# Gated cross-attention, then two transformer layers with attention and gated GELU MLP

A Trainium2 kernel in raw Bass, and a series of changes to it. Each change is traced through the code, then its result is given.

The kernel runs cross-attention over 32 pairs, then two layers of self-attention over 32 tiles and a gated GELU MLP over 8 groups of four tiles. PE does the matmuls and transposes into eight PSUM banks, ACT does copies, Exp and Gelu, DVE does statistics, softmax steps and residuals, Pool does the reciprocal square roots and the low parts of split keys and weights, and the sync queue loads weights and stores the result. `att_loop` and `mlp_loop` unroll their first and last trips around a `Fori`, and `lead_in` starts the first MLP groups during the last attention trips. Counting semaphores in the dictionaries `A` and `M`, offset per layer by `need`, order the engines and guard each PSUM bank.

## The inputs

The reference program's inputs, by name, type and shape:

~~~text
x: float32 [64, 64, 128]
ctx_1024: float32 [64, 64, 128]
mask_BxS2_bk0: bool [64, 64]
g_xattn: float32 [1]
g_ffn: float32 [1]
L0_xattn_Wq: float32 [128, 1024]
L0_xattn_Wkv: float32 [128, 2048]
L0_xattn_Wout: float32 [1024, 128]
L0_xattn_bout: float32 [128]
L0_xattn_g_media: float32 [128]
L0_xattn_b_media: float32 [128]
L0_xattn_g_latent: float32 [128]
L0_xattn_b_latent: float32 [128]
L0_ffn_wqkv: float32 [2, 128, 1536]
L0_ffn_q_scale: float32 [2, 64]
L0_ffn_k_scale: float32 [2, 64]
L0_ffn_wo: float32 [2, 512, 128]
L0_ffn_ln_g: float32 [2, 128]
L0_ffn_ln_b: float32 [2, 128]
L0_ffn_w1: float32 [2, 128, 682]
L0_ffn_b1: float32 [2, 682]
L0_ffn_w2: float32 [2, 341, 128]
L0_ffn_b2: float32 [2, 128]
~~~

## The kernel

This version passes the check below. Parts that the changes do not touch are left out, as marked.

~~~python
import concourse.bass as bass
from concourse import mybir
from contextlib import ExitStack
fp32 = mybir.dt.float32
bf16 = mybir.dt.bfloat16
fp32r = mybir.dt.float32r
u8 = mybir.dt.uint8
ALU = mybir.AluOpType
ACT = mybir.ActivationFunctionType
AX = mybir.AxisListType
BATCH, SEQ, DIM = 64, 64, 128
P = 128
PAIRS = BATCH // 2
XH, DH = 16, 64
HPB = XH // 2
KEYS = 2 * SEQ
FH = 8
INNER = FH * DH
LAYERS = 2
HID = DIM * 4 * 2 // 3
HB = [(0, 128), (128, 128), (256, HID - 256)]
GROUP = 4
GROUPS = PAIRS // GROUP
EPS = 1e-5
NEG = -1e30
X_SCALE = DH ** -0.5
F_SCALE = 8.0
def valid(i, n):
    return not isinstance(i, int) or 0 <= i < n
def wait(eng, sem, value):
    if not isinstance(value, int) or value > 0:
        eng.wait_ge(sem, value)
def att_loop(eng, tile, base, n, lead_in):
    def need(sem, value):
        if not isinstance(value, int) or value > 0:
            eng.wait_ge(sem, base + value)
    for t in range(6):
        lead_in(need, t - n)
        tile(need, t, t % 2)
    with eng.Fori(3, n // 2 - 1) as k:
        tile(need, k * 2, 0)
        tile(need, k * 2 + 1, 1)
    for t in range(n - 2, n + 4):
        lead_in(need, t - n)
        tile(need, t, t % 2)
def mlp_need(eng, base, base3):
    def need(sem, value, triple=False):
        if not isinstance(value, int) or value > 0:
            eng.wait_ge(sem, (base3 if triple else base) + value)
    return need
def mlp_loop(eng, group, need, n):
    group(need, 0, 0)
    group(need, 1, 1)
    with eng.Fori(1, n // 2 - 1) as k:
        group(need, k * 2, 0)
        group(need, k * 2 + 1, 1)
    for g in range(n - 2, n + 1):
        group(need, g, g % 2)
# ... lines 59 to 75 left out
def build(nc, x, ctx_t, mask, g_x, g_f, wq, wkv, wout, bout, g_media, b_media, g_latent, b_latent,
# ... lines 77 to 80 left out
    with stack:
        stack.enter_context(nc.allow_non_contiguous_dma(reason="parameters that lie one to a partition"))
        def sb(name, shape, dt=fp32):
            return stack.enter_context(nc.sbuf_tensor(name, shape, dt))
        def sem(name):
            return stack.enter_context(nc.semaphore(name))
        NB = 2 * pairs
        XC = sb("XC", [P, BATCH, DIM])
        X1 = sb("X1", [P, pairs, DIM])
        Y = XC[:, 0:pairs, :]
        XS = XC[:, PAIRS:BATCH, :].rearrange("p (k a) d -> p k (a d)", k=4)
# ... lines 92 to 97 left out
        G = sb("G", [P, DIM])
# ... lines 99 to 105 left out
        ST = sb("ST", [P, 2, 2, 6])
        MX = sb("MX", [P, 2, 2, 2])
# ... lines 108 to 117 left out
        XN = sb("XN", [P, 2, 2, DIM])
        KN = sb("KN", [P, 2, 2, DIM])
        KXh = sb("KXh", [P, 2, 2, DIM], fp32r)
        KXl = sb("KXl", [P, 2, 2, DIM], fp32r)
        KT = sb("KT", [P, 2, 2, KEYS])
        QP = sb("QP", [P, 2, 2, XH, SEQ])
        YT = sb("YT", [P, 2, XH, 2, SEQ])
# ... lines 125 to 129 left out
        WT = YTf[:, 0:3 * XH * DH].rearrange("p (w c o) -> p w c o", w=3, o=DIM)
# ... lines 131 to 165 left out
        FT = YTf[:, 0:1024].rearrange("p (c n) -> p c n", n=P)
        V = sb("V", [P, 2, 2, 4, DH])
# ... lines 168 to 174 left out
        MV = sb("MV", [P, GROUP, 2])
# ... lines 176 to 184 left out
        bank = [stack.enter_context(nc.psum_tensor(f"bank{i}", [P, 512], fp32)) for i in range(8)]
# ... lines 186 to 201 left out
        N_CONST = 8
        FIRST = min(12, NB)
# ... lines 204 to 216 left out
        LW, MW = 5, 11
        RAW_FREE = 3 * PAIRS // 4
        @block.sync
        def _(sp):
            sp.dma_start(ident[:, :], ident_d).then_inc(s_id, 16)
            sp.dma_start(Wq[:, :], wq).then_inc(s_wq, 16)
            for i, r in enumerate((slice(0, FIRST), slice(FIRST, NB))):
                sp.dma_start(XC[0:SEQ, r, :], ctx_t[r].rearrange("b s d -> s b d")).then_inc(s_in[i], 16)
                sp.dma_start(XC[SEQ:P, r, :], x[r].rearrange("b s d -> s b d")).then_inc(s_in[i], 16)
                if i == 0:
                    sp.dma_start(Wkv[:, :], wkv).then_inc(s_wk, 16)
                    sp.dma_start(Wout[:, :, :], wout.rearrange("(c p) o -> p c o", p=P)).then_inc(s_wo_, 16)
            sp.dma_start(X1[:, :, :], x.rearrange("(t b) s d -> (b s) t d", b=2)).then_inc(s_xp, 16)
            def load_attention(lay):
                wl = wqkv[bass.ds(lay, 1)].rearrange("l p n -> (l p) n")
                sp.dma_start(Wraw, wl[:, 0:2 * INNER]).then_inc(s_lw, 16)
                sp.dma_start(Wqkv[:, :], wl[:, 2 * INNER:]).then_inc(s_lw, 16)
                sp.dma_start(Wo[:, :, :], wo[bass.ds(lay, 1)].rearrange("l (c p) o -> p (l c) o", p=P)).then_inc(s_lw, 16)
                sp.dma_start(qks[:, 0, :], q_scale[bass.ds(lay, 1), :].to_broadcast([P, DH])).then_inc(s_lw, 16)
                sp.dma_start(qks[:, 1, :], k_scale[bass.ds(lay, 1), :].to_broadcast([P, DH])).then_inc(s_lw, 16)
            def load_mlp(lay):
                sp.dma_start(W1raw, w1[bass.ds(lay, 1)].rearrange("l p n -> (l p) n")).then_inc(s_mw, 16)
                w2l = w2[bass.ds(lay, 1)].rearrange("l k o -> (l k) o")
                b1l = b1[bass.ds(lay, 1), :].rearrange("l k -> k l")
                for j, (h0, hn_) in enumerate(HB):
                    sp.dma_start(W2[0:hn_, j, :], w2l[h0:h0 + hn_, :]).then_inc(s_mw, 16)
                    sp.dma_start(b1a[0:hn_, j:j + 1], b1l[h0:h0 + hn_, :]).then_inc(s_mw, 16)
                    sp.dma_start(b1g[0:hn_, j:j + 1], b1l[HID + h0:HID + h0 + hn_, :]).then_inc(s_mw, 16)
                sp.dma_start(b2t[:, :], b2[bass.ds(lay, 1), :].to_broadcast([P, DIM])).then_inc(s_mw, 16)
            sp.wait_ge(s_XN, min(RAW_FREE, pairs))
            load_attention(0)
            sp.wait_ge(s_A, 1)
            load_mlp(0)
            with sp.Fori(1, LAYERS) as lay:
                sp.wait_ge(s_A, lay * 1 + 1)
                load_attention(lay)
                sp.wait_ge(s_M, lay * 1 + 1)
                sp.wait_ge(s_ready, lay * pairs + pairs)
                load_mlp(lay)
            stores = [(g, g + 2) for g in range(0, groups - 2, 2)] + [(groups - 2, groups - 1), (groups - 1, groups)]
            for g0, g1 in stores:
                if g1 < groups:
                    sp.wait_ge(s_fin, g1)
                else:
                    sp.wait_ge(s_fin_last, 1)
                r = slice(g0 * GROUP, g1 * GROUP)
                sp.dma_start(out.rearrange("(t b) s d -> (b s) t d", b=2)[:, r, :], Y[:, r, :]).then_inc(s_out, 16)
            sp.wait_ge(s_out, 16 * len(stores))
        s_S, s_max, s_sub, s_exp = sem("scores"), sem("maxima"), sem("shifted"), sem("exps")
        s_sum, s_rec, s_pn = sem("sums"), sem("reciprocals"), sem("probs_normalised")
        s_PT, s_PTe = sem("probs_transposed"), sem("probsT_in_sbuf")
        s_Y, s_Ye = sem("mixed_keys"), sem("mixed_keys_in_sbuf")
        s_xb, s_xg, s_xv, s_xr = sem("x_biased"), sem("x1_aggr"), sem("x1_var_eps"), sem("x1_rstd")
        s_Q, s_Qe = sem("queries"), sem("queries_in_sbuf")
        s_KG, s_KN = sem("keys_scaled"), sem("keys_ready")
        s_PTl = sem("probsT_split")
        s_st, s_ag, s_v1, s_r1 = sem("x_stats"), sem("x_aggr"), sem("x_var_eps"), sem("x_rstd")
        s_v2, s_r2, s_r3 = sem("x_var2"), sem("x_rstd2"), sem("x_rstd_product")
        s_KXh = sem("keys_high")
        s_KT, s_KTe, s_KX = sem("keys_transposed"), sem("keysT_in_sbuf"), sem("keys_copied")
        s_OUT, s_xa, s_x1 = sem("cross_out"), sem("cross_out_added"), sem("x1_ready")
        S_BANK, Q_BANK, PT_BANK, Y_BANK, OUT_BANK, KT_BANK = (0, 1), (2, 3), 4, 5, 6, 7
        STEPS = 4 * pairs
        label = {"yc": "copied", "h": "hT_psum", "he": "hT_sbuf", "hl": "hT_low_part", "qk": "qk_psum",
                 "qs": "qk_sbuf", "sqd": "squares", "ssd": "norms2", "cl": "norms2_clipped",
                 "rnd": "inv_norms", "qnd": "qk_normed", "rad": "cos_part", "rbd": "sin_part",
                 "ad": "qk_rotated", "v": "v_psum", "ve": "v_sbuf", "f": "qkT_psum", "fe": "qkT_sbuf",
                 "s": "f_scores", "m": "f_max", "sb": "f_shifted", "e": "f_exp", "su": "f_sum",
                 "r": "f_rec", "pn": "f_probs", "pt": "f_probsT_psum", "pte": "f_probsT_sbuf",
                 "o": "f_outT_psum", "ote": "f_outT_sbuf", "wo": "f_proj", "res": "f_residual"}
        A = {k: sem(v) for k, v in label.items()}
        mnames = {"h": "m_shifted", "bs": "m_stats", "ba": "m_aggr", "ve": "m_var_eps", "rs": "m_rstd",
                  "hn": "m_normed", "t": "m_normedT", "te": "m_normedT_sbuf", "a": "m_up", "g": "m_gelu",
                  "u": "m_gated", "d": "m_down", "res": "m_residual",
                  "nh": "m_high_part", "nl": "m_low_part"}
        M = {k: sem(v) for k, v in mnames.items()}
        @block.tensor
        def _(pe):
            pe.wait_ge(s_id, 16)
            pe.wait_ge(s_wq, 16)
            for g in range(6):
                if g == 2:
                    pe.wait_ge(s_wk, 16)
                for i in range(4):
# ... lines 301 to 305 left out
            for g in range(8):
# ... lines 307 to 315 left out
                for i in range(4):
# ... lines 317 to 321 left out
                    last = nc.tensor.matmul(bank[g][:, i * P:(i + 1) * P], l, rr, start=True, stop=True)
                last.then_inc(s_pb if isb else s_pa, 1)
            def keys_transposed(t, par):
                pe.wait_ge(s_KN, t + 1)
                wait(pe, s_KTe, t)
                for b in range(2):
                    last = nc.tensor.transpose(bank[KT_BANK][:, b * KEYS:(b + 1) * KEYS],
                                               KN[:, par, b, :], ident[:, :])
                last.then_inc(s_KT, 1)
            def queries(t, par, c):
                pe.wait_ge(s_KTe, t + 1)
                wait(pe, s_Qe, 4 * t + c - 1)
                for i in range(4):
                    last = nc.tensor.matmul(bank[Q_BANK[c % 2]][:, i * P:(i + 1) * P], Am[:, 4 * c + i, :],
                                            KT[:, par, :, SEQ:KEYS], start=True, stop=True)
                last.then_inc(s_Q, 1)
            def probs_transposed(n, uu):
                pe.wait_ge(s_pn, n + 1)
                wait(pe, s_PTl, n)
                for i in range(4):
                    last = nc.tensor.transpose(bank[PT_BANK][:, i * P:(i + 1) * P], Pr[:, uu, i, :], ident[:, :])
                last.then_inc(s_PT, 1)
            def scores(t, par, uu):
# ... lines 345 to 354 left out
                nc.tensor.matmul(sv, ones_row[:, :], m,
                                 start=False, stop=True, skip_group_check=True).then_inc(s_S, 1)
            def mixed(t, par, uu):
                n, b = 4 * t + uu, uu // 2
                pe.wait_ge(s_PTl, n + 1)
                pe.wait_ge(s_KX, t + 1)
                wait(pe, s_Ye, n)
                for k, (l, r) in enumerate(((KXh, PTh), (KXh, PTl), (KXl, PTh))):
                    last = nc.tensor.matmul(bank[Y_BANK][:, :], l[:, par, b, :], r[:, uu % 2, :],
                                            start=(k == 0), stop=(k == 2))
                last.then_inc(s_Y, 1)
            def cross_out(t, par, quarter):
                if quarter == 0:
                    pe.wait_ge(s_Ye, 4 * t + 4)
                    wait(pe, s_xa, t)
                for h in range(4 * quarter, 4 * quarter + 4):
                    last = nc.tensor.matmul(bank[OUT_BANK][:, 0:DIM], YT[:, par, h, :, :], Bm[:, h, :],
                                            start=(h == 0), stop=(h == XH - 1))
                if quarter == 3:
                    last.then_inc(s_OUT, 1)
            pe.wait_ge(s_aa, 2)
            pe.wait_ge(s_av, 2)
# ... lines 377 to 408 left out
            def att_tile(need, t, p):
                q = 1 - p
                if valid(t, pairs):
# ... lines 412 to 414 left out
                    nc.tensor.matmul(bank[2][64:P, 0:P], yc[:, p, 64:P], shift[:, :],
                                     start=True, stop=True).then_inc(A["h"], 1)
                if valid(t - 2, pairs):
                    j = t - 2
# ... lines 419 to 478 left out
                                bank[2][64 * e:64 * e + 64, b * 256:(b + 1) * 256].rearrange("p (c d) -> p c d", d=DH),
                                hT[:, q, 64 * b:64 * b + 64], wv[:, :, e, :], start=True, stop=True)
                    last.then_inc(A["v"], 1)
                if valid(t - 3, pairs):
                    j = t - 3
                    need(A["ote"], j + 1)
                    for c in range(4):
                        last = nc.tensor.matmul(bank[7][:, 0:DIM], OTf[:, c, :], Wo[:, c, :],
                                                start=(c == 0), stop=(c == 3))
                    last.then_inc(A["wo"], 1)
            def mlp_shifted(need, g):
                if valid(g, groups):
                    need(M["hn"], g)
                    ytile = Y[:, bass.ds(g * GROUP, GROUP), :]
                    hb = bank[0][:, :].rearrange("p (t d) -> p t d", t=GROUP)
                    nc.tensor.matmul(hb[:, :, 0:64], ident[:, :], ytile[:, :, 0:64], start=True, stop=False,
                                     skip_group_check=True)
                    nc.tensor.matmul(hb[:, :, 64:P], shift[:, :], ytile[:, :, 64:P],
                                     start=False, stop=True, skip_group_check=True).then_inc(M["h"], 1)
            def mlp_transposed(need, g):
                if valid(g, groups):
                    need(M["hn"], g + 1)
                    need(M["te"], g)
                    for k in range(GROUP):
                        last = nc.tensor.transpose(bank[1][:, k * P:(k + 1) * P], hn[:, k, :], ident[:, :])
                    last.then_inc(M["t"], 1)
            def mlp_group(need, g, p):
                if valid(g, groups):
                    need(M["nl"], g + 1)
                    for k, (h0, hw) in enumerate(HB):
                        need(M["u"], 3 * g + k - 2, True)
                        if k == 0:
                            need(M["res"], g - 1)
                        for o, bk in ((0, 2 + k), (HID, 5 + k)):
                            for m, (l, r) in enumerate(((W1h, nTh), (W1h, nTl), (W1l, nTh))):
                                last = nc.tensor.matmul(bank[bk][0:hw, :], l[:, o + h0:o + h0 + hw], r[:, :],
                                                        start=(m == 0), stop=(m == 2))
                        last.then_inc(M["a"], 1)
                mlp_transposed(need, g + 1)
                if valid(g - 1, groups):
                    j = g - 1
                    need(M["res"], j)
                    need(M["u"], 3 * min(g, groups - 1) + 1 if isinstance(g, int) else 3 * g + 1, True)
                    if isinstance(g, int) and g == groups:
                        need(M["u"], 3 * groups, True)
                    for k in range(GROUP):
                        for c, (h0, hw) in enumerate(HB):
                            last = nc.tensor.matmul(bank[2][:, k * DIM:(k + 1) * DIM],
                                                    u[0:hw, 1 - p, c, k * P:(k + 1) * P],
                                                    W2[0:hw, c, :], start=(c == 0), stop=(c == 2))
                    last.then_inc(M["d"], 1)
                mlp_shifted(need, g + 2)
            with pe.Fori(0, LAYERS) as lay:
                li = lay * pairs
                gi = lay * groups
                gi3 = lay * (3 * groups)
                pe.wait_ge(s_lw, lay * (16 * LW) + 16 * LW)
                pe.wait_ge(s_ws, lay * 2 + 2)
                pe.wait_ge(s_M, lay * 1 + 1)
                need = mlp_need(pe, gi, gi3)
                def lead_in(att_need, late):
                    if late == 0:
                        att_need(A["qs"], pairs)
                        mlp_shifted(need, 0)
                    if late == 2:
                        mlp_transposed(need, 0)
                        mlp_shifted(need, 1)
                att_loop(pe, att_tile, li, pairs, lead_in)
                pe.wait_ge(s_mw, lay * (16 * MW) + 16 * MW)
                pe.wait_ge(s_w1, lay * 2 + 2)
                pe.wait_ge(s_A, lay * 1 + 2)
                mlp_loop(pe, mlp_group, need, groups)
        @block.scalar
        def _(act):
            act.dma_start(mask_u8[:, :, :], mask[None, :, :]).then_inc(s_msk, 16)
            for dst, src in ((G[0:SEQ, :], g_media[None, :].to_broadcast([SEQ, DIM])),
                             (G[SEQ:P, :], g_latent[None, :].to_broadcast([SEQ, DIM])),
                             (Bt[0:SEQ, :], b_media[None, :].to_broadcast([SEQ, DIM])),
                             (Bt[SEQ:P, :], b_latent[None, :].to_broadcast([SEQ, DIM]))):
                act.dma_start(dst, src).then_inc(s_gb, 16)
            for dst, src in ((bout_t[:, :], bout[None, :].to_broadcast([P, DIM])),
                             (gates[:, 0:1], g_x[None, :].to_broadcast([P, 1])),
                             (gates[:, 1:2], g_f[None, :].to_broadcast([P, 1])),
# ... lines 562 to 567 left out
            for g in (0, 2, 4):
                act.wait_ge(s_tr, g + 1)
                act.activation(WT[:, g // 2, 0:4, :], bank[g][:, :], ACT.Copy).then_inc(s_wta, 1)
            for g in (0, 2):
                act.wait_ge(s_pa, g + 1)
                act.activation(Am[:, g // 2:8:2, :], bank[g][:, :], ACT.Copy).then_inc(s_aa, 1)
            for g in (0, 2):
                act.wait_ge(s_pb, g + 1)
                act.activation(Bm[:, g // 2:8:2, :], bank[4 + g][:, :], ACT.Copy).then_inc(s_ba, 1)
            act.wait_ge(s_ctab, 16 * N_CONST)
            act.activation(causal[:, :], hT[:, 0, 0:SEQ], ACT.Copy).then_inc(s_cb, 1)
            act.activation(identb[:, :], ident[:, :], ACT.Copy).then_inc(s_cb, 1)
            act.activation(tg[:, :], gates[:, :], ACT.Tanh).then_inc(s_tanh, 1)
            def keysT_out(t, par):
                act.wait_ge(s_KT, t + 1)
                wait(act, s_S, 4 * (t - 1))
                wait(act, s_Q, 4 * (t - 1))
                kb = bank[KT_BANK][:, 0:2 * KEYS]
                act.activation(KT[:, par, :, :], kb, ACT.Copy).then_inc(s_KTe, 1)
            def queries_out(t, par, c):
                act.wait_ge(s_Q, 4 * t + c + 1)
                wait(act, s_S, 4 * (t - 1))
                src = bank[Q_BANK[c % 2]][:, :].rearrange("p (h b q) -> p b h q", h=4, b=2)
                act.activation(QP[:, par, :, 4 * c:4 * c + 4, :], src, ACT.Copy).then_inc(s_Qe, 1)
            def probsT_out(n, uu):
                act.wait_ge(s_PT, n + 1)
                wait(act, s_Y, n - 1)
                act.activation(PTh[:, uu % 2, :], bank[PT_BANK][:, :], ACT.Copy).then_inc(s_PTe, 1)
            def keys_high(t, par):
                act.wait_ge(s_KN, t + 1)
                wait(act, s_Y, 4 * (t - 1))
                act.activation(KXh[:, par, :, :], KN[:, par, :, :], ACT.Copy).then_inc(s_KXh, 1)
            def exps(n, uu):
                act.wait_ge(s_sub, n + 1)
                act.activation(Pr[:, uu, :, :], Pr[:, uu, :, :], ACT.Exp, scale=X_SCALE).then_inc(s_exp, 1)
            def mixed_out(t, par, uu):
                b, half = uu // 2, uu % 2
                act.wait_ge(s_Y, 4 * t + uu + 1)
                wait(act, s_OUT, t - 1)
                src = bank[Y_BANK][:, :].rearrange("p (h q) -> p h q", q=SEQ)
                act.activation(YT[:, par, 8 * half:8 * half + 8, b, :], src, ACT.Copy).then_inc(s_Ye, 1)
            keysT_out(0, 0)
            for c in range(4):
# ... lines 611 to 635 left out
            act.wait_ge(s_lw, 16 * LW)
            act.activation(Wh[:, :], Wraw, ACT.Copy).then_inc(s_ws, 1)
            body(pairs)
            def att_tile(need, t, p):
                q = 1 - p
                if valid(t, pairs):
                    need(A["h"], t + 1)
                    need(A["v"], t - 1)
                    act.activation(hTh[:, p, :], bank[2][:, 0:P], ACT.Copy)
                    act.activation(hT[:, p, :], bank[2][:, 0:P], ACT.Copy).then_inc(A["he"], 1)
                if valid(t - 2, pairs):
                    j = t - 2
                    need(A["f"], j + 1)
                    need(A["s"], j)
                    act.activation(FT[:, 0:4, :], bank[3][:, :], ACT.Copy)
                    act.activation(FT[:, 4:8, :], bank[4][:, :], ACT.Copy).then_inc(A["fe"], 1)
                if valid(t, pairs):
                    need(A["qk"], t + 1)
# ... lines 654 to 656 left out
                if valid(t - 3, pairs):
                    j = t - 3
                    need(A["pt"], j + 1)
                    need(A["o"], j)
                    act.activation(PTf[:, :, :], bank[7][:, :], ACT.Copy).then_inc(A["pte"], 1)
                if valid(t, pairs):
                    need(A["qnd"], t - 1)
                    act.activation(qs[:, p, 0, :, :], bank[0][:, :], ACT.Copy)
                    act.activation(qs[:, p, 1, :, :], bank[1][:, :], ACT.Copy).then_inc(A["qs"], 1)
                if valid(t, pairs) and valid(t + 1, pairs):
                    if isinstance(t, int) and t == 0:
                        need(s_ready, pairs)
                    copy_tile(t + 1, 1 - p)
                if valid(t - 3, pairs):
# ... lines 671 to 673 left out
                    act.activation(OTf[0:64, :, :], bank[3][0:64, :], ACT.Copy)
                    act.activation(OTf[64:P, :, :], bank[4][64:P, :], ACT.Copy).then_inc(A["ote"], 1)
                if valid(t - 2, pairs):
                    j = t - 2
                    need(A["sb"], j + 1)
                    act.activation(Pf[:, p, :, :, :], Pf[:, p, :, :, :], ACT.Exp, scale=F_SCALE).then_inc(A["e"], 1)
                if valid(t - 1, pairs):
                    j = t - 1
                    need(A["v"], j + 1)
                    need(A["o"], j - 1)
                    act.activation(V[:, q, :, :, :], bank[2][:, :], ACT.Copy).then_inc(A["ve"], 1)
            def copy_tile(t, p):
                act.activation(yc[:, p, :], Y[:, bass.ds(t, 1), :].rearrange("p o d -> p (o d)"),
                               ACT.Copy).then_inc(A["yc"], 1)
            def mlp_transposed_out(need, g):
                if valid(g, groups):
                    need(M["t"], g + 1)
                    need(M["nl"], g)
                    act.activation(nT[:, :], bank[1][:, :], ACT.Identity, bias=lnb[:, 0:1],
                                   scale=lng[:, 0:1]).then_inc(M["te"], 1)
            def mlp_group(need, g, p):
                if valid(g, groups):
                    for k, (h0, hw) in enumerate(HB):
                        need(M["a"], 3 * g + k + 1, True)
                        need(M["u"], 3 * g + k - 2, True)
                        act.activation(ge[0:hw, k, :], bank[5 + k][0:hw, :], ACT.Gelu,
                                       bias=b1g[0:hw, k:k + 1]).then_inc(M["g"], 1)
                mlp_transposed_out(need, g + 1)
            def mlp_weights_high(lay):
                act.wait_ge(s_mw, lay * (16 * MW) + 16 * MW)
                act.activation(W1h[:, :], W1raw, ACT.Copy).then_inc(s_w1, 1)
            def layer(lay):
                need = mlp_need(act, lay * groups, lay * (3 * groups))
                def lead_in(att_need, late):
                    if late == -1:
                        mlp_weights_high(lay)
                    if late == 2:
                        act.wait_ge(s_rt, lay * 2 + 2)
                        mlp_transposed_out(need, 0)
                act.wait_ge(s_ready, lay * pairs + 1)
                copy_tile(0, 0)
                att_loop(act, att_tile, lay * pairs, pairs, lead_in)
                mlp_loop(act, mlp_group, need, groups)
            with act.Fori(0, LAYERS) as lay:
                layer(lay)
        @block.vector
        def _(dve):
            def row_stats(t, par):
                dve.bn_stats(ST[:, par, 0, :], XC[:, bass.ds(2 * t, 1), :])
                dve.bn_stats(ST[:, par, 1, :], XC[:, bass.ds(2 * t + 1, 1), :]).then_inc(s_st, 1)
                dve.wait_ge(s_st, t + 1)
                dve.memset(scratch[:, 5:6], 0.0)
                for b in range(2):
                    last = dve.bn_aggr(MX[:, par, b, :], ST[:, par, b, :])
                last.then_inc(s_ag, 1)
                dve.wait_ge(s_ag, t + 1)
                dve.tensor_scalar(V1[:, par, :], MX[:, par, :, 1], EPS, None, ALU.add).then_inc(s_v1, 1)
            def second_variance(t, par):
                dve.wait_ge(s_r1, t + 1)
                dve.tensor_tensor(V2[:, par, :], R1[:, par, :], R1[:, par, :], ALU.mult).then_inc(s_v2, 1)
                dve.wait_ge(s_v2, 3 * t + 1)
                dve.tensor_tensor(V2[:, par, :], V2[:, par, :], MX[:, par, :, 1], ALU.mult).then_inc(s_v2, 1)
                dve.wait_ge(s_v2, 3 * t + 2)
                dve.tensor_scalar(V2[:, par, :], V2[:, par, :], EPS, None, ALU.add).then_inc(s_v2, 1)
            def latents_rstd(t, par):
                dve.wait_ge(s_r2, t + 1)
                dve.tensor_tensor(R1[SEQ:P, par, :], R1[SEQ:P, par, :], R2[SEQ:P, par, :],
                                  ALU.mult).then_inc(s_r3, 1)
            def normalise(t, par):
                dve.wait_ge(s_r3, t + 1)
                wait(dve, s_KG, t - 1)
                for b in range(2):
                    bb = bass.ds(2 * t + b, 1)
                    last = dve.tensor_scalar(XN[:, par, b, :], XC[:, bb, :].rearrange("p o d -> p (o d)"),
                                             MX[:, par, b, 0:1], R1[:, par, b:b + 1], ALU.subtract, ALU.mult)
                last.then_inc(s_XN, 1)
            def softmax_first(n, uu):
                dve.wait_ge(s_S, n + 1)
                sv = bank[S_BANK[uu % 2]][:, :].rearrange("p (h k) -> p h k", h=4)
                dve.tensor_reduce(mx[:, uu, :], sv, AX.X, ALU.max).then_inc(s_max, 1)
                dve.wait_ge(s_max, n + 1)
                wait(dve, s_PT, n - 3)
                dve.tensor_tensor(Pr[:, uu, :, :], sv, mx[:, uu, :, None].to_broadcast([P, 4, KEYS]),
                                  ALU.subtract).then_inc(s_sub, 1)
            def softmax_second(n, uu):
                dve.wait_ge(s_exp, n + 1)
                dve.tensor_reduce(sm[:, uu, :], Pr[:, uu, :, :], AX.X, ALU.add).then_inc(s_sum, 1)
                dve.wait_ge(s_sum, n + 1)
                dve.reciprocal(rc[:, uu, :], sm[:, uu, :]).then_inc(s_rec, 1)
            def add_cross(t):
                dve.wait_ge(s_OUT, t + 1)
                dve.wait_ge(s_xb, t + 1)
                x1 = X1[:, bass.ds(t, 1), :].rearrange("p o d -> p (o d)")
                dve.scalar_tensor_tensor(x1, bank[OUT_BANK][:, 0:DIM], tg[:, 0:1], x1,
                                         ALU.mult, ALU.add).then_inc(s_xa, 1)
            def x1_stats(t):
                dve.wait_ge(s_xa, t + 1)
                dve.memset(scratch[:, 5:6], 0.0)
                dve.bn_stats(ST1[:, :], X1[:, bass.ds(t, 1), :]).then_inc(s_bn, 1)
                dve.wait_ge(s_bn, t + 1)
                dve.memset(scratch[:, 5:6], 0.0)
                dve.bn_aggr(MX1[:, :], ST1[:, :]).then_inc(s_xg, 1)
                dve.wait_ge(s_xg, t + 1)
                dve.tensor_scalar(VX1[:, :], MX1[:, 1:2], EPS, None, ALU.add).then_inc(s_xv, 1)
            def x1_normalise(t):
                dve.wait_ge(s_xr, t + 1)
                dve.tensor_scalar(Y[:, bass.ds(t, 1), :].rearrange("p o d -> p (o d)"),
                                  X1[:, bass.ds(t, 1), :].rearrange("p o d -> p (o d)"),
                                  MX1[:, 0:1], RX1[:, :], ALU.subtract, ALU.mult).then_inc(s_ready, 1)
            def probsT_split(n, uu):
                dve.wait_ge(s_PTe, n + 1)
                wait(dve, s_Y, n - 1)
                dve.tensor_tensor(PTl[:, uu % 2, :], bank[PT_BANK][:, :], PTh[:, uu % 2, :].bitcast(fp32),
                                  ALU.subtract).then_inc(s_PTl, 1)
# ... lines 788 to 810 left out
            def body(t0):
                for dt in range(2):
                    t = t0 + dt
                    par = dt
                    for uu in range(4):
# ... lines 816 to 823 left out
                        if uu == 3 and valid(t - 2, pairs):
                            add_cross(t - 2)
                            if isinstance(t, int) and t - 2 == pairs - 1:
                                dve.wait_ge(s_xa, pairs)
                                dve.memset(scratch[:, 2:3], 0.0).then_inc(s_M, 1)
                            x1_stats(t - 2)
                        if uu == 1 and valid(t - 3, pairs):
# ... lines 831 to 848 left out
            body(pairs + 2)
            dve.wait_ge(s_xa, pairs)
            dve.memset(scratch[:, 1:2], 0.0).then_inc(s_A, 1)
            def att_tile(need, t, p):
                q = 1 - p
# ... lines 854 to 858 left out
                if valid(t - 4, pairs):
                    j = t - 4
                    need(A["wo"], j + 1)
                    y = Y[:, bass.ds(t - 4, 1), :].rearrange("p o d -> p (o d)")
                    dve.tensor_tensor(y, bank[7][:, 0:DIM], y, ALU.add).then_inc(A["res"], 1)
                if valid(t - 1, pairs):
                    j = t - 1
# ... lines 866 to 903 left out
                if valid(t - 2, pairs):
# ... lines 905 to 908 left out
                    dve.reciprocal(fr[:, p, :, :], fs[:, p, :, :]).then_inc(A["r"], 1)
            def mlp_stats(need, g):
                if valid(g, groups):
                    need(M["h"], g + 1)
                    hb = bank[0][:, :].rearrange("p (t d) -> p t d", t=GROUP)
                    for k in range(GROUP):
                        last = dve.bn_stats(ST2[:, k, :], hb[:, k, :])
                    last.then_inc(M["bs"], 1)
                    need(M["bs"], g + 1)
                    dve.memset(scratch[:, 0:1], 0.0)
                    for k in range(GROUP):
                        last = dve.bn_aggr(MV[:, k, :], ST2[:, k, :])
                    last.then_inc(M["ba"], 1)
                    need(M["ba"], g + 1)
                    dve.tensor_scalar(ve[:, :], MV[:, :, 1], EPS, None, ALU.add).then_inc(M["ve"], 1)
            def mlp_normed(need, g):
                if valid(g, groups):
                    need(M["rs"], g + 1)
                    need(M["t"], g)
                    hb = bank[0][:, :].rearrange("p (t d) -> p t d", t=GROUP)
                    for k in range(GROUP):
                        last = dve.tensor_scalar(hn[:, k, :], hb[:, k, :], MV[:, k, 0:1], rs[:, k:k + 1],
                                                 ALU.subtract, ALU.mult)
                    last.then_inc(M["hn"], 1)
            def mlp_split(need, g):
                if valid(g, groups):
                    need(M["te"], g + 1)
                    need(M["a"], 3 * g, True)
                    dve.tensor_copy(nTh[:, :], nT[:, :]).then_inc(M["nh"], 1)
                    need(M["nh"], g + 1)
                    dve.tensor_tensor(nTl[:, :], nT[:, :], nTh[:, :].bitcast(fp32),
                                      ALU.subtract).then_inc(M["nl"], 1)
            def mlp_group(need, g, p):
                if valid(g, groups):
                    for k, (h0, hw) in enumerate(HB):
                        need(M["g"], 3 * g + k + 1, True)
                        need(M["d"], g - 1)
                        dve.scalar_tensor_tensor(u[0:hw, p, k, :], bank[2 + k][0:hw, :], b1a[0:hw, k:k + 1],
                                                 ge[0:hw, k, :], ALU.add, ALU.mult).then_inc(M["u"], 1)
                        if k == 0:
                            mlp_normed(need, g + 1)
                mlp_split(need, g + 1)
                if valid(g - 1, groups):
                    j = g - 1
                    need(M["d"], j + 1)
                    y = Y[:, bass.ds((g - 1) * GROUP, GROUP), :]
                    dve.tensor_tensor(y, bank[2][:, :].rearrange("p (t d) -> p t d", t=GROUP), y,
                                      ALU.add).then_inc(M["res"], 1)
                if valid(g - 1, groups):
                    need(M["res"], j + 1)
                    if isinstance(g, int) and g == groups:
                        dve.memset(scratch[:, 2:3], 0.0).then_inc(s_M, 1)
                    dve.tensor_tensor(y, y, b2t[:, None, :].to_broadcast([P, GROUP, DIM]), ALU.add).then_inc(s_ready, GROUP)
                mlp_stats(need, g + 2)
            with dve.Fori(0, LAYERS) as lay:
                li = lay * pairs
                gi = lay * groups
                gi3 = lay * (3 * groups)
                need = mlp_need(dve, gi, gi3)
                def lead_in(att_need, late):
                    if late == 1 - pairs:
                        dve.wait_ge(s_lw, lay * (16 * LW) + 16 * LW)
                        dve.tensor_tensor(RT1[:, :, :], rot[:, 0:2, :], qks[:, :, :], ALU.mult)
                        for o, s_ in ((0, 32), (32, 0)):
                            last = dve.tensor_tensor(RT2[:, :, o:o + 32], rot[:, 2:4, o:o + 32], qks[:, :, s_:s_ + 32], ALU.mult)
                        last.then_inc(s_rt, 1)
                        dve.wait_ge(s_rt, lay * 2 + 1)
                        dve.wait_ge(s_pm, 2)
                        dve.wait_ge(s_M, lay * 1 + 1)
                        dve.memset(scratch[:, 3:4], 0.0)
                        dve.tensor_copy(lng[:, :], lnp[:, bass.ds(lay, 1)])
                        dve.tensor_copy(lnb[:, :], lnp[:, bass.ds(lay + LAYERS, 1)]).then_inc(s_rt, 1)
                    if late == 0:
                        mlp_stats(need, 0)
                    if late == 1:
                        mlp_normed(need, 0)
                    if late == 3:
                        mlp_split(need, 0)
                        mlp_stats(need, 1)
                att_loop(dve, att_tile, li, pairs, lead_in)
                dve.wait_ge(A["res"], li + pairs)
                dve.memset(scratch[:, 1:2], 0.0).then_inc(s_A, 1)
                dve.wait_ge(s_mw, lay * (16 * MW) + 16 * MW)
                dve.memset(scratch[:, 3:4], 0.0)
# ... lines 993 to 998 left out
        def _(pool):
            pool.memset(mhb[:, :], -0.5).then_inc(s_pm, 1)
            pool.wait_ge(s_pm, 1)
            def rows_rstd(t, par):
                pool.wait_ge(s_v1, t + 1)
                pool.tensor_tensor(R1[:, par, :], V1[:, par, :], mhb[:, 0:2], ALU.pow).then_inc(s_r1, 1)
            def rows_rstd2(t, par):
                pool.wait_ge(s_v2, 3 * t + 3)
                pool.tensor_tensor(R2[:, par, :], V2[:, par, :], mhb[:, 0:2], ALU.pow).then_inc(s_r2, 1)
            def scale_keys(t, par):
                pool.wait_ge(s_XN, t + 1)
                wait(pool, s_KT, t - 1)
                wait(pool, s_KX, t - 1)
                pool.tensor_tensor(KN[:, par, :, :], XN[:, par, :, :], G[:, None, :].to_broadcast([P, 2, DIM]),
                                   ALU.mult).then_inc(s_KG, 1)
                pool.wait_ge(s_KG, t + 1)
                pool.tensor_tensor(KN[:, par, :, :], KN[:, par, :, :], Bt[:, None, :].to_broadcast([P, 2, DIM]),
                                   ALU.add).then_inc(s_KN, 1)
            def keys_low(t, par):
                pool.wait_ge(s_KXh, t + 1)
                pool.tensor_tensor(KXl[:, par, :, :], KN[:, par, :, :], KXh[:, par, :, :].bitcast(fp32),
                                   ALU.subtract).then_inc(s_KX, 1)
            def add_bias(t):
                x1 = X1[:, bass.ds(t, 1), :].rearrange("p o d -> p (o d)")
                pool.tensor_tensor(x1, x1, bout_t[:, :], ALU.add).then_inc(s_xb, 1)
            def x1_rstd(t):
                pool.wait_ge(s_xv, t + 1)
                pool.tensor_tensor(RX1[:, :], VX1[:, :], mhb[:, 0:1], ALU.pow).then_inc(s_xr, 1)
            def attention_weights_low(lay):
                pool.wait_ge(s_ws, lay * 2 + 1)
                pool.tensor_tensor(Wl[:, :], Wraw, Wh[:, :].bitcast(fp32), ALU.subtract).then_inc(s_ws, 1)
            def mlp_weights_low(lay):
                pool.wait_ge(s_w1, lay * 2 + 1)
                pool.tensor_tensor(W1l[:, :], W1raw, W1h[:, :].bitcast(fp32), ALU.subtract).then_inc(s_w1, 1)
# ... lines 1033 to 1092 left out
            def mlp_rstd(need, g):
                if valid(g, groups):
                    need(M["ve"], g + 1)
                    pool.tensor_tensor(rs[:, :], ve[:, :], mhb[:, 0:GROUP], ALU.pow).then_inc(M["rs"], 1)
            def mlp_group(need, g, p):
                mlp_rstd(need, g + 2)
            def last_group(need, g, p):
                mlp_rstd(need, g + 2)
                if valid(g - 2, groups):
                    r = bass.ds((g - 2) * GROUP, GROUP)
                    pool.wait_ge(s_ready, (g - 1) * GROUP + LAYERS * pairs)
                    pool.tensor_tensor(scratch[:, 7:8], mhb[:, 0:1], mhb[:, 0:1], ALU.add)
                    pool.tensor_tensor(Y[:, r, :], Y[:, r, :], tg[:, None, 1:2].to_broadcast([P, GROUP, DIM]),
# ... lines 1106 to 1110 left out
                def lead_in(att_need, late):
                    if late == 1 - pairs:
                        pool.wait_ge(s_rt, lay * 2 + 2)
                        pool.tensor_tensor(scratch[:, 4:5], mhb[:, 0:1], mhb[:, 0:1], ALU.add)
                    if late == 0:
                        mlp_weights_low(lay)
                    if late == 1:
                        mlp_rstd(need, 0)
# ... lines 1119 to 1148 left out
_INS = ["x", "ctx_1024", "mask_BxS2_bk0", "g_xattn", "g_ffn", "L0_xattn_Wq", "L0_xattn_Wkv",
# ... lines 1150 to 1153 left out
def kernel(**inputs):
# ... lines 1155 to 1159 left out
    for name, a in [(n, inputs[n]) for n in _INS] + list(zip(("ident", "shift", "causal", "rot"), tables())):
        a = np.ascontiguousarray(a)
        arrays[f"in_{name}"] = a
        args.append(nc.dram_tensor(f"in_{name}", a.shape, mybir.dt.from_np(a.dtype), kind="ExternalInput").ap())
    shape = (BATCH, SEQ, DIM)
    args.append(nc.dram_tensor("out", shape, fp32, kind="ExternalOutput").ap())
# ... lines 1166 to 1169 left out
~~~

## The check

Each version is built for the chip and then run in the instruction-level simulator with its race detector on. The run must end, and the outputs must be finite and agree with the reference within bounds. A version can fail by a data race (a PSUM bank conflict among them), a semaphore race, a deadlock, NaN or inf, wrong values, a read of memory that it has not written, or a refusal by the build. The simulator fills memory that was never written with NaN and refuses most reads of bytes that still belong to an earlier tile.

## Change 1, to the kernel above

~~~diff
--- before.py
+++ after.py
@@ -534,11 +534,10 @@
                 gi3 = lay * (3 * groups)
                 pe.wait_ge(s_lw, lay * (16 * LW) + 16 * LW)
                 pe.wait_ge(s_ws, lay * 2 + 2)
-                pe.wait_ge(s_M, lay * 1 + 1)
+                pe.wait_ge(s_M, lay + 1)
                 need = mlp_need(pe, gi, gi3)
                 def lead_in(att_need, late):
                     if late == 0:
-                        att_need(A["qs"], pairs)
                         mlp_shifted(need, 0)
                     if late == 2:
                         mlp_transposed(need, 0)
@@ -546,7 +545,7 @@
                 att_loop(pe, att_tile, li, pairs, lead_in)
                 pe.wait_ge(s_mw, lay * (16 * MW) + 16 * MW)
                 pe.wait_ge(s_w1, lay * 2 + 2)
-                pe.wait_ge(s_A, lay * 1 + 2)
+                pe.wait_ge(s_A, lay + 2)
                 mlp_loop(pe, mlp_group, need, groups)
         @block.scalar
         def _(act):
@@ -685,6 +684,11 @@
             def copy_tile(t, p):
                 act.activation(yc[:, p, :], Y[:, bass.ds(t, 1), :].rearrange("p o d -> p (o d)"),
                                ACT.Copy).then_inc(A["yc"], 1)
+            def mlp_unshifted(need, g):
+                if valid(g, groups):
+                    need(M["hn"], g)
+                    act.activation(bank[0][:, :].rearrange("p (t d) -> p t d", t=GROUP)[:, :, 0:DIM // 2],
+                                   Y[:, bass.ds(g * GROUP, GROUP), 0:DIM // 2], ACT.Copy).then_inc(M["hc"], 1)
             def mlp_transposed_out(need, g):
                 if valid(g, groups):
                     need(M["t"], g + 1)
~~~

The change drops PE's wait on `A["qs"]` before `mlp_shifted(need, 0)`, writes two PE wait values as `lay + 1` and `lay + 2`, and defines `mlp_unshifted` on ACT. Two things are to be checked: whether ACT's last attention copy out of `bank[0]` is still ordered before PE's first MLP write there, and whether nothing executes `mlp_unshifted` while `mnames` lacks `"hc"`.

ACT's last attention copy out of `bank[0]` goes into `qs` in `att_tile` at t = 31; its partner from `bank[1]` brings `A["qs"]` to 32 within the layer. Later in the same trip ACT issues the two `OTf` copies for j = 28, and the second brings `A["ote"]` to 29. The last block of PE's `att_tile` at t = 31 opens with `need(A["ote"], j + 1)`, a wait for exactly 29, before its `lead_in` with late = 0 at t = 32.

The PSUM page of the Trainium skill states that ScalarE's queue is strict FIFO, so count 29 stands behind both `qs` copies. Everything the deleted wait told PE is still known before `mlp_shifted(need, 0)`, whose own `need(M["hn"], g)` has value 0 and emits nothing. The values `lay + 1` and `lay + 2` equal the old spellings.

`mlp_unshifted` is a new name, and the diff holds its definition without a call. `M["hc"]` is looked up only when that body executes. The key missing from `mnames` is never asked for, and ACT's instruction stream is unchanged.

Verdict: it passes the check.

Result: the version passed the check.

## Change 2, on top of change 1

~~~diff
--- before.py
+++ after.py
@@ -285,7 +285,7 @@
                  "r": "f_rec", "pn": "f_probs", "pt": "f_probsT_psum", "pte": "f_probsT_sbuf",
                  "o": "f_outT_psum", "ote": "f_outT_sbuf", "wo": "f_proj", "res": "f_residual"}
         A = {k: sem(v) for k, v in label.items()}
-        mnames = {"h": "m_shifted", "bs": "m_stats", "ba": "m_aggr", "ve": "m_var_eps", "rs": "m_rstd",
+        mnames = {"hc": "m_unshifted", "h": "m_shifted", "bs": "m_stats", "ba": "m_aggr", "ve": "m_var_eps", "rs": "m_rstd",
                   "hn": "m_normed", "t": "m_normedT", "te": "m_normedT_sbuf", "a": "m_up", "g": "m_gelu",
                   "u": "m_gated", "d": "m_down", "res": "m_residual",
                   "nh": "m_high_part", "nl": "m_low_part"}
@@ -488,13 +488,11 @@
                     last.then_inc(A["wo"], 1)
             def mlp_shifted(need, g):
                 if valid(g, groups):
-                    need(M["hn"], g)
+                    need(M["hc"], g + 1)
                     ytile = Y[:, bass.ds(g * GROUP, GROUP), :]
                     hb = bank[0][:, :].rearrange("p (t d) -> p t d", t=GROUP)
-                    nc.tensor.matmul(hb[:, :, 0:64], ident[:, :], ytile[:, :, 0:64], start=True, stop=False,
-                                     skip_group_check=True)
-                    nc.tensor.matmul(hb[:, :, 64:P], shift[:, :], ytile[:, :, 64:P],
-                                     start=False, stop=True, skip_group_check=True).then_inc(M["h"], 1)
+                    nc.tensor.matmul(hb[:, :, DIM // 2:], shift[:, :], ytile[:, :, DIM // 2:],
+                                     start=True, stop=True).then_inc(M["h"], 1)
             def mlp_transposed(need, g):
                 if valid(g, groups):
                     need(M["hn"], g + 1)
@@ -534,7 +532,7 @@
                 gi3 = lay * (3 * groups)
                 pe.wait_ge(s_lw, lay * (16 * LW) + 16 * LW)
                 pe.wait_ge(s_ws, lay * 2 + 2)
-                pe.wait_ge(s_M, lay + 1)
+                pe.wait_ge(s_M, lay * 1 + 1)
                 need = mlp_need(pe, gi, gi3)
                 def lead_in(att_need, late):
                     if late == 0:
@@ -545,7 +543,7 @@
                 att_loop(pe, att_tile, li, pairs, lead_in)
                 pe.wait_ge(s_mw, lay * (16 * MW) + 16 * MW)
                 pe.wait_ge(s_w1, lay * 2 + 2)
-                pe.wait_ge(s_A, lay + 2)
+                pe.wait_ge(s_A, lay * 1 + 2)
                 mlp_loop(pe, mlp_group, need, groups)
         @block.scalar
         def _(act):
@@ -703,6 +701,7 @@
                         act.activation(ge[0:hw, k, :], bank[5 + k][0:hw, :], ACT.Gelu,
                                        bias=b1g[0:hw, k:k + 1]).then_inc(M["g"], 1)
                 mlp_transposed_out(need, g + 1)
+                mlp_unshifted(need, g + 2)
             def mlp_weights_high(lay):
                 act.wait_ge(s_mw, lay * (16 * MW) + 16 * MW)
                 act.activation(W1h[:, :], W1raw, ACT.Copy).then_inc(s_w1, 1)
@@ -711,9 +710,13 @@
                 def lead_in(att_need, late):
                     if late == -1:
                         mlp_weights_high(lay)
+                    if late == 0:
+                        att_need(A["res"], GROUP)
+                        mlp_unshifted(need, 0)
                     if late == 2:
                         act.wait_ge(s_rt, lay * 2 + 2)
                         mlp_transposed_out(need, 0)
+                        mlp_unshifted(need, 1)
                 act.wait_ge(s_ready, lay * pairs + 1)
                 copy_tile(0, 0)
                 att_loop(act, att_tile, lay * pairs, pairs, lead_in)
~~~

The change has ACT copy the unshifted half of `Y` into `bank[0]` through `mlp_unshifted`, leaving PE one matmul for the shifted half behind `M["hc"]`. Two things are to be checked: whether ACT's first `mlp_unshifted` write to `bank[0]` is ordered after the last attention copy out of that bank, and whether every `Y` tile that `mlp_unshifted` reads already holds its attention residual.

At t = 31 ACT copies `bank[0]` into `qs`, and the `bank[1]` copy behind it raises `A["qs"]` to 32. At t = 32 `att_need(A["res"], GROUP)` precedes `mlp_unshifted(need, 0)`, which writes `bank[0]`; its `need(M["hn"], g)` has value 0 and emits nothing. The fourth `A["res"]` is DVE's residual of tile 3, made at t = 7, 24 trips before the copy. The waits printed in between ask for 30 of `A["sb"]`, 31 of `A["v"]` and 29 of `A["o"]`, signals of tiles 29, 30 and 28. None of these counts the copy of tile 31, so the detector finds ACT's write unordered against ACT's read.

The rule that breaks is the simulator's: the ScalarE page of the Trainium skill gives about 93 ns of overlap between neighbouring ACTIVATEs, and five stand between these two.

Group 0 reads `Y` tiles 0 to 3, exactly the four residuals awaited. Group 1 waits for `M["hn"]` at 1, which DVE raises at late = 1, well behind tile 7's residual. Later groups wait on increments made after `dve.wait_ge(A["res"], li + pairs)`. The residuals are in place; the write into `bank[0]` is the race.

Verdict: it fails with a data race.

Result: the version failed with a data race.

~~~text
RaceCondition: Single-core race (core 0)
WRITE(bank0) without proper synchronization with prior op READ(bank0) which is Activation instruction #1028, but this WRITE is only synchronized with Activation instructions through #1027.
Prior Instruction I-3339 : ACT Activation wait:S[qk_normed]>=R[Activation_tmp_3294] out=[dt.float32@QP_set+3072:[[4096, 128], [1, 512]]] in=[dt.float32@bank0_set:[[512, 128], [1, 512]], 0, 1, 0] func=ActivationFunctionType.Copy 
Current Instruction I-3351 : ACT Activation wait:S[f_residual]>=R[Activation_tmp_3092] out=[dt.float32@bank0_set:[[512, 128], [128, 4], [1, 64]]] in=[dt.float32@XC_set:[[8192, 128], [128, 4], [1, 64]], 0, 1, 0] func=ActivationFunctionType.Copy  update:S[m_unshifted]++1
~~~

## Change 3, on top of change 1

~~~diff
--- before.py
+++ after.py
@@ -285,7 +285,7 @@
                  "r": "f_rec", "pn": "f_probs", "pt": "f_probsT_psum", "pte": "f_probsT_sbuf",
                  "o": "f_outT_psum", "ote": "f_outT_sbuf", "wo": "f_proj", "res": "f_residual"}
         A = {k: sem(v) for k, v in label.items()}
-        mnames = {"h": "m_shifted", "bs": "m_stats", "ba": "m_aggr", "ve": "m_var_eps", "rs": "m_rstd",
+        mnames = {"hc": "m_unshifted", "h": "m_shifted", "bs": "m_stats", "ba": "m_aggr", "ve": "m_var_eps", "rs": "m_rstd",
                   "hn": "m_normed", "t": "m_normedT", "te": "m_normedT_sbuf", "a": "m_up", "g": "m_gelu",
                   "u": "m_gated", "d": "m_down", "res": "m_residual",
                   "nh": "m_high_part", "nl": "m_low_part"}
@@ -488,13 +488,11 @@
                     last.then_inc(A["wo"], 1)
             def mlp_shifted(need, g):
                 if valid(g, groups):
-                    need(M["hn"], g)
+                    need(M["hc"], g + 1)
                     ytile = Y[:, bass.ds(g * GROUP, GROUP), :]
                     hb = bank[0][:, :].rearrange("p (t d) -> p t d", t=GROUP)
-                    nc.tensor.matmul(hb[:, :, 0:64], ident[:, :], ytile[:, :, 0:64], start=True, stop=False,
-                                     skip_group_check=True)
-                    nc.tensor.matmul(hb[:, :, 64:P], shift[:, :], ytile[:, :, 64:P],
-                                     start=False, stop=True, skip_group_check=True).then_inc(M["h"], 1)
+                    nc.tensor.matmul(hb[:, :, DIM // 2:], shift[:, :], ytile[:, :, DIM // 2:],
+                                     start=True, stop=True).then_inc(M["h"], 1)
             def mlp_transposed(need, g):
                 if valid(g, groups):
                     need(M["hn"], g + 1)
@@ -507,7 +505,7 @@
                     need(M["nl"], g + 1)
                     for k, (h0, hw) in enumerate(HB):
                         need(M["u"], 3 * g + k - 2, True)
-                        if k == 0:
+                        if k == 1:
                             need(M["res"], g - 1)
                         for o, bk in ((0, 2 + k), (HID, 5 + k)):
                             for m, (l, r) in enumerate(((W1h, nTh), (W1h, nTl), (W1l, nTh))):
@@ -515,19 +513,20 @@
                                                         start=(m == 0), stop=(m == 2))
                         last.then_inc(M["a"], 1)
                 mlp_transposed(need, g + 1)
+                mlp_shifted(need, g + 2)
                 if valid(g - 1, groups):
                     j = g - 1
                     need(M["res"], j)
-                    need(M["u"], 3 * min(g, groups - 1) + 1 if isinstance(g, int) else 3 * g + 1, True)
                     if isinstance(g, int) and g == groups:
                         need(M["u"], 3 * groups, True)
+                    else:
+                        need(M["u"], 3 * g + 2, True)
                     for k in range(GROUP):
                         for c, (h0, hw) in enumerate(HB):
-                            last = nc.tensor.matmul(bank[2][:, k * DIM:(k + 1) * DIM],
+                            last = nc.tensor.matmul(bank[3][:, k * DIM:(k + 1) * DIM],
                                                     u[0:hw, 1 - p, c, k * P:(k + 1) * P],
                                                     W2[0:hw, c, :], start=(c == 0), stop=(c == 2))
                     last.then_inc(M["d"], 1)
-                mlp_shifted(need, g + 2)
             with pe.Fori(0, LAYERS) as lay:
                 li = lay * pairs
                 gi = lay * groups
@@ -702,6 +701,8 @@
                         need(M["u"], 3 * g + k - 2, True)
                         act.activation(ge[0:hw, k, :], bank[5 + k][0:hw, :], ACT.Gelu,
                                        bias=b1g[0:hw, k:k + 1]).then_inc(M["g"], 1)
+                        if k == 1:
+                            mlp_unshifted(need, g + 2)
                 mlp_transposed_out(need, g + 1)
             def mlp_weights_high(lay):
                 act.wait_ge(s_mw, lay * (16 * MW) + 16 * MW)
@@ -711,9 +712,14 @@
                 def lead_in(att_need, late):
                     if late == -1:
                         mlp_weights_high(lay)
+                    if late == 0:
+                        att_need(A["res"], GROUP)
+                        att_need(A["qs"], pairs)
+                        mlp_unshifted(need, 0)
                     if late == 2:
                         act.wait_ge(s_rt, lay * 2 + 2)
                         mlp_transposed_out(need, 0)
+                        mlp_unshifted(need, 1)
                 act.wait_ge(s_ready, lay * pairs + 1)
                 copy_tile(0, 0)
                 att_loop(act, att_tile, lay * pairs, pairs, lead_in)
@@ -943,27 +949,26 @@
                     dve.tensor_tensor(nTl[:, :], nT[:, :], nTh[:, :].bitcast(fp32),
                                       ALU.subtract).then_inc(M["nl"], 1)
             def mlp_group(need, g, p):
+                mlp_normed(need, g + 1)
                 if valid(g, groups):
                     for k, (h0, hw) in enumerate(HB):
                         need(M["g"], 3 * g + k + 1, True)
                         need(M["d"], g - 1)
                         dve.scalar_tensor_tensor(u[0:hw, p, k, :], bank[2 + k][0:hw, :], b1a[0:hw, k:k + 1],
                                                  ge[0:hw, k, :], ALU.add, ALU.mult).then_inc(M["u"], 1)
-                        if k == 0:
-                            mlp_normed(need, g + 1)
                 mlp_split(need, g + 1)
+                mlp_stats(need, g + 2)
                 if valid(g - 1, groups):
                     j = g - 1
                     need(M["d"], j + 1)
                     y = Y[:, bass.ds((g - 1) * GROUP, GROUP), :]
-                    dve.tensor_tensor(y, bank[2][:, :].rearrange("p (t d) -> p t d", t=GROUP), y,
+                    dve.tensor_tensor(y, bank[3][:, :].rearrange("p (t d) -> p t d", t=GROUP), y,
                                       ALU.add).then_inc(M["res"], 1)
                 if valid(g - 1, groups):
                     need(M["res"], j + 1)
                     if isinstance(g, int) and g == groups:
                         dve.memset(scratch[:, 2:3], 0.0).then_inc(s_M, 1)
                     dve.tensor_tensor(y, y, b2t[:, None, :].to_broadcast([P, GROUP, DIM]), ALU.add).then_inc(s_ready, GROUP)
-                mlp_stats(need, g + 2)
             with dve.Fori(0, LAYERS) as lay:
                 li = lay * pairs
                 gi = lay * groups
~~~

The change moves the unshifted half of `bank[0]` to ACT, moves the down projection to `bank[3]`, and reorders the MLP steps on PE, ACT and DVE. Two things are to be checked: whether the `M["u"]` and `M["res"]` waits separate all uses of `bank[3]`, and whether the waits on `M["hc"]`, `M["h"]` and `M["hn"]` guard `bank[0]` without forming a cycle.

PE writes `bank[3]` twice in group g: the up projection at k = 1 and the down projection of group g - 1. The first waits for 3g - 1 of `M["u"]`, DVE's read at k = 1 of group g - 1, and for g - 1 of `M["res"]`, DVE's read of the previous down projection. The second waits for 3g + 2 of `M["u"]`, DVE's read at k = 1 of group g; at g = 8 it waits for all 24 and, by `need(M["res"], j)`, for 7 of `M["res"]`, DVE's read of group 6's down projection. Each write follows the read of what it replaces.

For `bank[0]`, DVE opens group g with `mlp_normed(need, g + 1)`, fed by the preceding group's statistics and transpose, and raises `M["hn"]` to g + 2. ACT's `mlp_unshifted(need, g + 2)` waits for that count after its k = 1 Gelu, which needs PE's up projections and `M["u"]` counts of group g - 1. It raises `M["hc"]` to g + 3, which `mlp_shifted` awaits ahead of the down projection. DVE's `mlp_stats(need, g + 2)` awaits `M["h"]` at g + 3, ahead of its wait for g of `M["d"]`. From group 1 on ACT overwrites what `mlp_normed` has read, and for group 0 it first waits for 32 of `A["qs"]`, which stands behind attention's last copy out of `bank[0]`. Every wait points at a step its producer reaches without the waiter, so no circle closes.

Verdict: it passes the check.

Result: the version passed the check.

## Change 4, to the kernel above

~~~diff
--- before.py
+++ after.py
@@ -248,9 +248,9 @@
             sp.wait_ge(s_A, 1)
             load_mlp(0)
             with sp.Fori(1, LAYERS) as lay:
-                sp.wait_ge(s_A, lay * 1 + 1)
+                sp.wait_ge(s_A, lay + 1)
                 load_attention(lay)
-                sp.wait_ge(s_M, lay * 1 + 1)
+                sp.wait_ge(s_M, lay + 1)
                 sp.wait_ge(s_ready, lay * pairs + pairs)
                 load_mlp(lay)
             stores = [(g, g + 2) for g in range(0, groups - 2, 2)] + [(groups - 2, groups - 1), (groups - 1, groups)]
@@ -274,9 +274,8 @@
         s_v2, s_r2, s_r3 = sem("x_var2"), sem("x_rstd2"), sem("x_rstd_product")
         s_KXh = sem("keys_high")
         s_KT, s_KTe, s_KX = sem("keys_transposed"), sem("keysT_in_sbuf"), sem("keys_copied")
-        s_OUT, s_xa, s_x1 = sem("cross_out"), sem("cross_out_added"), sem("x1_ready")
+        s_OUT, s_xa = sem("cross_out"), sem("cross_out_added")
         S_BANK, Q_BANK, PT_BANK, Y_BANK, OUT_BANK, KT_BANK = (0, 1), (2, 3), 4, 5, 6, 7
-        STEPS = 4 * pairs
         label = {"yc": "copied", "h": "hT_psum", "he": "hT_sbuf", "hl": "hT_low_part", "qk": "qk_psum",
                  "qs": "qk_sbuf", "sqd": "squares", "ssd": "norms2", "cl": "norms2_clipped",
                  "rnd": "inv_norms", "qnd": "qk_normed", "rad": "cos_part", "rbd": "sin_part",
@@ -285,7 +284,8 @@
                  "r": "f_rec", "pn": "f_probs", "pt": "f_probsT_psum", "pte": "f_probsT_sbuf",
                  "o": "f_outT_psum", "ote": "f_outT_sbuf", "wo": "f_proj", "res": "f_residual"}
         A = {k: sem(v) for k, v in label.items()}
-        mnames = {"h": "m_shifted", "bs": "m_stats", "ba": "m_aggr", "ve": "m_var_eps", "rs": "m_rstd",
+        mnames = {"hc": "m_unshifted", "h": "m_shifted", "bs": "m_stats", "ba": "m_aggr",
+                  "ve": "m_var_eps", "rs": "m_rstd",
                   "hn": "m_normed", "t": "m_normedT", "te": "m_normedT_sbuf", "a": "m_up", "g": "m_gelu",
                   "u": "m_gated", "d": "m_down", "res": "m_residual",
                   "nh": "m_high_part", "nl": "m_low_part"}
@@ -488,13 +488,11 @@
                     last.then_inc(A["wo"], 1)
             def mlp_shifted(need, g):
                 if valid(g, groups):
-                    need(M["hn"], g)
+                    need(M["hc"], g + 1)
                     ytile = Y[:, bass.ds(g * GROUP, GROUP), :]
                     hb = bank[0][:, :].rearrange("p (t d) -> p t d", t=GROUP)
-                    nc.tensor.matmul(hb[:, :, 0:64], ident[:, :], ytile[:, :, 0:64], start=True, stop=False,
-                                     skip_group_check=True)
-                    nc.tensor.matmul(hb[:, :, 64:P], shift[:, :], ytile[:, :, 64:P],
-                                     start=False, stop=True, skip_group_check=True).then_inc(M["h"], 1)
+                    nc.tensor.matmul(hb[:, :, DIM // 2:], shift[:, :], ytile[:, :, DIM // 2:],
+                                     start=True, stop=True).then_inc(M["h"], 1)
             def mlp_transposed(need, g):
                 if valid(g, groups):
                     need(M["hn"], g + 1)
@@ -538,7 +536,6 @@
                 need = mlp_need(pe, gi, gi3)
                 def lead_in(att_need, late):
                     if late == 0:
-                        att_need(A["qs"], pairs)
                         mlp_shifted(need, 0)
                     if late == 2:
                         mlp_transposed(need, 0)
@@ -685,6 +682,11 @@
             def copy_tile(t, p):
                 act.activation(yc[:, p, :], Y[:, bass.ds(t, 1), :].rearrange("p o d -> p (o d)"),
                                ACT.Copy).then_inc(A["yc"], 1)
+            def mlp_unshifted(need, g):
+                if valid(g, groups):
+                    need(M["hn"], g)
+                    act.activation(bank[0][:, :].rearrange("p (t d) -> p t d", t=GROUP)[:, :, 0:DIM // 2],
+                                   Y[:, bass.ds(g * GROUP, GROUP), 0:DIM // 2], ACT.Copy).then_inc(M["hc"], 1)
             def mlp_transposed_out(need, g):
                 if valid(g, groups):
                     need(M["t"], g + 1)
@@ -699,6 +701,7 @@
                         act.activation(ge[0:hw, k, :], bank[5 + k][0:hw, :], ACT.Gelu,
                                        bias=b1g[0:hw, k:k + 1]).then_inc(M["g"], 1)
                 mlp_transposed_out(need, g + 1)
+                mlp_unshifted(need, g + 2)
             def mlp_weights_high(lay):
                 act.wait_ge(s_mw, lay * (16 * MW) + 16 * MW)
                 act.activation(W1h[:, :], W1raw, ACT.Copy).then_inc(s_w1, 1)
@@ -707,9 +710,14 @@
                 def lead_in(att_need, late):
                     if late == -1:
                         mlp_weights_high(lay)
+                    if late == 0:
+                        att_need(A["res"], GROUP)
+                        att_need(A["qs"], pairs)
+                        mlp_unshifted(need, 0)
                     if late == 2:
                         act.wait_ge(s_rt, lay * 2 + 2)
                         mlp_transposed_out(need, 0)
+                        mlp_unshifted(need, 1)
                 act.wait_ge(s_ready, lay * pairs + 1)
                 copy_tile(0, 0)
                 att_loop(act, att_tile, lay * pairs, pairs, lead_in)
~~~

The change has ACT copy the unshifted half of `Y` into `bank[0]`, moves the `A["qs"]` wait from PE to ACT, removes `s_x1` and `STEPS`, and respells two sync waits. Two things are to be checked: whether `M["hc"]` carries the release of `bank[0]` by attention through to PE's `mlp_shifted`, and whether each later `mlp_unshifted` follows DVE's last read of the previous group in `bank[0]`.

Attention's last copy out of `bank[0]` is ACT's at t = 31, followed by the `bank[1]` copy that makes the layer's 32nd `A["qs"]`. At late = 0 ACT takes `att_need(A["qs"], pairs)`, so its own copies have finished before `mlp_unshifted(need, 0)` writes columns 0 to 63 of each tile. That write increments `M["hc"]`, and PE's `mlp_shifted` waits for `need(M["hc"], g + 1)`, which is 1. PE thus inherits the release. By the PSUM page of the Trainium skill, a starting matmul clears written bits and not data, so ACT's half survives.

For g of 1 or more, `mlp_unshifted` waits for g of `M["hn"]`. The g-th increment sits on the last `tensor_scalar` of `mlp_normed(need, g - 1)`, DVE's final read of that group, behind `mlp_stats`. Each overwrite follows that read.

The wait is reachable: in group g, DVE raises `M["hn"]` to g + 2 after k = 0, and PE's `mlp_transposed(need, g + 1)` needs no later `M["hc"]`. ACT then writes, PE's closing `mlp_shifted` proceeds, and DVE's closing `mlp_stats` finds `M["h"]` at g + 3. No circle forms.

Verdict: it passes the check.

Result: the version passed the check.
